# Cross-attention, rotary self-attention and top-two mixture-of-experts over 2048 tokens

A Trainium2 kernel in Tile, and a series of changes to it. Each change is traced through the code, then its result is given.

The kernel handles 2048 tokens as 16 tiles of 128 rows, and `tile_of(T)` is a software pipeline: it forms cross-attention scores for tile T while tiles T - 1 to T - 3 go through output, self-attention and routing. TensorE multiplies into PSUM, ScalarE does exponentials and copies, VectorE does reductions, 32-wide transposes and elementwise work, and GpSimd does small elementwise work and the indirect DMAs. `r_chosen` picks two of eight experts per token, and `r_placed` scatters each 265-float row of `xr` twice into the DRAM buffer `routed`, which has a region of `CAP` = 2048 rows per expert. Blocks later load 128 consecutive rows of `routed`, run one expert and scatter into `out`. Several steps are generators, advanced one piece at a time between other instructions; semaphores derived from the tracked reads and writes order the engines and DMAs.

## The inputs

The reference program's inputs, by name, type and shape:

~~~text
x: float32 [64, 32, 256]
ctx_512: float32 [64, 257, 128]
L0_xattn_Wq: float32 [256, 1024]
L0_xattn_Wk: float32 [128, 1024]
L0_xattn_Wv: float32 [128, 1024]
L0_xattn_Wo: float32 [1024, 256]
L0_xattn_bo: float32 [256]
L0_attn_Wq: float32 [256, 256]
L0_attn_bq: float32 [256]
L0_attn_Wk: float32 [256, 256]
L0_attn_bk: float32 [256]
L0_attn_Wv: float32 [256, 256]
L0_attn_bv: float32 [256]
L0_attn_Wo: float32 [256, 256]
L0_attn_bo: float32 [256]
L0_attn_nrope_freq: float32 [1]
L0_ffn_Wr: float32 [8, 256]
L0_ffn_br: float32 [8]
L0_ffn_Wl1: float32 [8, 256, 1024]
L0_ffn_bl1: float32 [8, 1024]
L0_ffn_Wl2: float32 [8, 512, 256]
L0_ffn_bl2: float32 [8, 256]
L0_ffn_biases_N: float32 [8]
~~~

## The kernel

This version passes the check below. Parts that the changes do not touch are left out, as marked.

~~~python
import math
from contextlib import ExitStack
import concourse.bass as bass
import concourse.tile as tile
from concourse import mybir
from concourse.masks import make_identity
from concourse._compat import with_exitstack
FP = mybir.dt.float32
U32 = mybir.dt.uint32
AF = mybir.ActivationFunctionType
ALU = mybir.AluOpType
AX = mybir.AxisListType
PSUM = bass.MemoryType.PSUM
PE = mybir.EngineType.PE
SP = mybir.EngineType.SP
DVE = mybir.EngineType.DVE
ACT = mybir.EngineType.Activation
POOL = mybir.EngineType.Pool
P = 128
D = 256
TOK = 2048
NT = TOK // P
SEQ = 32
NB = 64
KVD = 128
M = 257
MC = 2
ML = MC * P
XH = 16
HD = 64
AH = 4
NE = 8
HID = 512
CAP = TOK
RW = D + NE + 1
NBK = (2 * TOK) // P + NE - 1
# ... lines 37 to 39 left out
WBUF = 3
EARLY = 12
EARLY_TILE = 9
SURE = 34 - EARLY
MOST = NBK - EARLY
EPS = 1e-5
BASE = 10000.0
MIN_L = 1.0 - 17 / 100.0
SDT_L = (BASE - MIN_L * BASE) * 2.0
ANGLE = 2.0 * math.pi / (SEQ - 1)
QK_SCALE = HD**-0.5
# ... lines 51 to 75 left out
):
    nc = tc.nc
    ctx.enter_context(tc.manual_schedule(engines={SP, PE}))
    const = ctx.enter_context(tc.tile_pool(name="const", bufs=1))
    def load(dst, src):
        nc.sync.dma_start(out=dst, in_=src)
    def later(dst, src):
        nc.gpsimd.dma_start(out=dst, in_=src)
    ident = const.tile([P, P], FP, name="ident")
    make_identity(nc, ident)
    minus_half = const.tile([P, 1], FP, name="minus_half")
    nc.gpsimd.memset(minus_half, -0.5)
    zero = const.tile([P, 1], FP, name="zero")
    nc.gpsimd.memset(zero, 0.0)
    wv_sb = const.tile([P, XH * HD], FP, name="wv_sb")
    wo_sb = const.tile([P, XH // 2, D], FP, name="wo_sb")
    xbo_bc = const.tile([P, D], FP, name="xbo_bc")
    last_sb = const.tile([P, NB], FP, name="last_sb")
    awqkv_sb = const.tile([P, 2, 3 * D], FP, name="awqkv_sb")
    awo_sb = const.tile([P, 2, D], FP, name="awo_sb")
    abqkv_bc = const.tile([P, 3 * D], FP, name="abqkv_bc")
    abo_bc = const.tile([P, D], FP, name="abo_bc")
    wr_bc = const.tile([P, NE, D], FP, name="wr_bc")
    br_bc = const.tile([P, NE], FP, name="br_bc")
    bn_bc = const.tile([P, NE], FP, name="bn_bc")
    base = const.tile([P, 1], FP, name="base")
    cos = const.tile([P, 1, 16], FP, name="cos")
    sin = const.tile([P, 1, 16], FP, name="sin")
    def iota(shape, pattern, start, by_partition, name):
        it = const.tile([P] + shape, FP, name=name)
        nc.gpsimd.iota(
            it,
            pattern,
            base=start,
            channel_multiplier=by_partition,
            allow_small_or_imprecise_dtypes=True,
        )
        return it
# ... lines 114 to 116 left out
    seen = const.tile([P, NE], FP, name="seen")
    tbe = ctx.enter_context(tc.tile_pool(name="tbe", bufs=1, side="right"))
    q0 = ctx.enter_context(tc.tile_pool(name="q0", bufs=1, side="right"))
    xp_ = ctx.enter_context(tc.tile_pool(name="xs", bufs=6))
    scoring = ExitStack()
    ps_s = scoring.enter_context(tc.tile_pool(name="ps_s", bufs=2, space=PSUM, side="right"))
    kp = scoring.enter_context(tc.tile_pool(name="k", bufs=2, side="right"))
    qp = scoring.enter_context(tc.tile_pool(name="q", bufs=2, side="right"))
    pp = scoring.enter_context(tc.tile_pool(name="p", bufs=2, side="right"))
    wqk_sb = q0.tile([P, 2 * XH * HD + XH // 2 * KVD], FP, tag="big", name="wqk_sb")
    wq_sb = wqk_sb[:, : 2 * XH * HD].rearrange("p (c k) -> p c k", c=2)
    wk_sb = wqk_sb[:, 2 * XH * HD :].rearrange("p (c k) -> p c k", k=KVD)
    class Table:
        def __init__(self, pool, n, done, name):
            self.n = n
            self.done = None
            self.other = pool.tile([P, n], FP, name=f"{name}_other")
            nc.gpsimd.memset(self.other, 1.0)
            self.pieces = self.formed(pool, n, done, name)
        def formed(self, pool, n, done, name):
            def small(shape, what, dt=FP):
                return pool.tile([P] + shape, dt, name=f"{name}_{what}")
            def over_blocks(op, a, b, what):
                by = small([n, NE], what + "_by")
                nc.vector.tensor_tensor(by, a, b, op)
                total = small([n, 1], what)
                nc.vector.tensor_reduce(total, by, AX.X, ALU.add)
                return by, total
# ... lines 145 to 197 left out
            yield
            def differ(a, b, part):
                lo, hi = eb[:, a : b - 1, 0], eb[:, a + 1 : b, 0]
                dst = self.other[:, a + 1 : b]
                if part:
                    lo, hi = eb[:, a:b, 0], eb[:, a:b, 0]
                    lo = lo.rearrange("p (q j) -> p q j", j=part)[:, :, :-1]
                    hi = hi.rearrange("p (q j) -> p q j", j=part)[:, :, 1:]
                    dst = self.other[:, a:b].rearrange("p (q j) -> p q j", j=part)[:, :, 1:]
                nc.vector.tensor_tensor(dst, hi, lo, ALU.not_equal)
# ... lines 208 to 242 left out
        def number(self, k, i, most):
            return nc.values_load(
                self.meta[0:1, k, i : i + 1],
                engines=[SP],
                min_val=0,
                max_val=most,
                skip_runtime_bounds_check_because="formed from counts that bound it",
            )
    attn = ExitStack()
    with attn:
        ps_g = attn.enter_context(tc.tile_pool(name="ps_g", bufs=4, space=PSUM))
        vp = attn.enter_context(tc.tile_pool(name="v", bufs=2))
        ptp = attn.enter_context(tc.tile_pool(name="pt", bufs=2))
        t2p = attn.enter_context(tc.tile_pool(name="t2", bufs=2))
        wk = attn.enter_context(tc.tile_pool(name="wk", bufs=2))
        w1 = attn.enter_context(tc.tile_pool(name="w1", bufs=1))
        sm = attn.enter_context(tc.tile_pool(name="sm", bufs=4))
        xs, kvs = {}, {}
        def load_x(t):
            xs[t] = xp_.tile([P, D], FP, tag="x", name=f"x{t}")
            load(xs[t], x[t * P : (t + 1) * P, :])
        def load_keys(t):
            kvT = kp.tile([P, Q4, M], FP, tag="kvT", name=f"kvT{t}")
            load(kvT, ctx_t[:, Q4 * t : Q4 * t + Q4, :])
            kvs[t] = [kvT, None]
        def load_values(t):
            kvA = vp.tile([P, Q4, MC, KVD], FP, tag="kvA", name=f"kvA{t}")
            load(kvA, ctx_a[:, Q4 * t : Q4 * t + Q4, :, :])
            kvs[t][1] = kvA
# ... lines 272 to 288 left out
        def gtile(shape, name):
            return ps_g.tile(shape, FP, tag="g", name=name)
        moments = {}
        def moments_of(t, name):
            st = sm.tile([P, 6], FP, tag="st", name=f"st{name}{t}")
            mv = sm.tile([P, 2], FP, tag="mv", name=f"mv{name}{t}")
            nc.vector.bn_stats(st, xs[t])
            nc.vector.bn_aggr(mv, st)
            ve = sm.tile([P, 1], FP, tag="ve", name=f"ve{name}{t}")
            nc.vector.tensor_scalar(ve, mv[:, 1:2], EPS, None, ALU.add)
            rstd = sm.tile([P, 1], FP, tag="rstd", name=f"rstd{name}{t}")
            nc.gpsimd.tensor_tensor(rstd, ve, minus_half, ALU.pow)
            moments[name, t] = mv, rstd
        def normed(t, name, xn=None):
            if (name, t) not in moments:
                moments_of(t, name)
            mv, rstd = moments.pop((name, t))
            if xn is None:
                xn = w1.tile([P, D], FP, tag="xn" + name, name=f"xn{name}{t}")
            nc.vector.tensor_scalar(xn, xs[t], mv[:, 0:1], rstd, ALU.subtract, ALU.mult)
            return xn
        def transposed(dst, src, n, name):
            pt = gtile([P, n, P], f"tr{name}")
            for k in range(n):
                nc.tensor.transpose(pt[:, k, :], src[:, k * P : (k + 1) * P], ident)
            nc.scalar.copy(dst, pt)
        xqT, q1, queries = {}, {}, {}
        normed_q = {}
        def q_norm(t):
            normed_q[t] = normed(t, "q")
        def q_turn(t):
            xqT[t] = q0.tile([P, 2, P], FP, tag="xqT", name=f"xqT{t}")
            transposed(xqT[t], normed_q.pop(t), 2, f"q{t}")
            q1[t] = q0.tile([P, XH // 2, P], FP, tag="q1", name=f"q1{t}")
            queries[t] = qp.tile([P, Q4, XH, SEQ], FP, tag="q", name=f"q{t}")
# ... lines 324 to 336 left out
        def q_products(t, half):
# ... lines 338 to 348 left out
            return pq
        def q_copies(t, half, pq, both=False):
            for r in range(2):
                dst = queries[t].rearrange("p b (c r) n -> p r c b n", r=2)
                copy = nc.vector.tensor_copy if both and r else nc.scalar.copy
                copy(
                    dst[:, r, 4 * half : 4 * half + 4, :, :],
                    pq[r].rearrange("p c (b n) -> p c b n", n=SEQ),
                )
        def q_second(t, half, both=False):
            q_copies(t, half, q_products(t, half), both)
        probs, sums, turned, moved = {}, {}, {}, {}
        raw = {}
        def scores(s, half):
            products(s, half)
            exponentials(s, half)
        def products(s, half):
            t, b = divmod(s, Q4)
            if b == 0 and half == 0:
                probs[t] = pp.tile([P, Q4, Q4, M], FP, tag="pr", name=f"pr{t}")
                sums[t] = sm.tile([P, Q4, Q4], FP, tag="sums", name=f"sums{t}")
            if s % 2 == 0 and half == 0:
                turned[s // 2] = ptp.tile([P, Q4, 2, MC, P], FP, tag="pt", name=f"pt{s}")
            qb = queries[t][:, b, :, :].rearrange("p h n -> p (h n)")
            pss = ps_s.tile([P, 2, 512], FP, tag="s", name=f"s{s}_{half}")
# ... lines 374 to 379 left out
            nmx = sm.tile([P, 2], FP, tag="nmx", name=f"nmx{s}_{half}")
            nc.vector.tensor_reduce(nmx, pss[:, :, :M], AX.X, ALU.max, negate=True)
            raw[s, half] = pss, nmx
        def exponentials(s, half):
            t, b = divmod(s, Q4)
            pss, nmx = raw.pop((s, half))
            for i in range(2):
                g = 2 * half + i
                nc.scalar.activation(
                    probs[t][:, b, g, :], pss[:, i, :M], AF.Exp, bias=nmx[:, i : i + 1],
                    accum_out=sums[t][:, b, g : g + 1],
                )
        def turn(s, half):
            turn_one(s, half, 0)
            turn_one(s, half, 1)
        def turn_one(s, half, i):
            t, b = divmod(s, Q4)
            pt = turned[s // 2][:, :, s % 2].rearrange("p q c (g n) -> p g c q n", n=SEQ)
            g = 2 * half + i
            nc.vector.transpose(
                pt[:, g],
                probs[t][:, b, g, :ML].rearrange("p (c j k) -> p c j k", k=32, j=Q4),
            )
        def move(k, shared=False, apart=False):
            moved[k] = t2p.tile([P, Q4, 2, MC, P], FP, tag="t2", name=f"t2_{k}")
# ... lines 405 to 415 left out
        spread = [w1.tile([P, Q4 + 1, 32], FP, tag=f"spread{i}", name=f"spread{i}") for i in range(2)]
        for sp in spread:
            nc.gpsimd.memset(sp, 0.0)
        u_ring = [w1.tile([P, D], FP, tag=f"u{i}", name=f"u{i}") for i in range(3)]
# ... lines 420 to 422 left out
        def ended(t):
# ... lines 424 to 432 left out
            ends[t] = wk.tile([P, Q4 + 1, SEQ], FP, tag="end", name=f"end{t}")
            nc.vector.transpose(ends[t], sp)
            load(inv_d[t].rearrange("h (k n) -> (h k) n", n=SEQ), ends[t][:, Q4, :])
        def load_scales(t, load=load):
            scales[t] = w1.tile([P, 2, XH * SEQ], FP, tag="scale", name=f"scale{t}")
            for r in range(2):
                load(
                    scales[t][r * HD : (r + 1) * HD],
                    inv_d[t]
                    .rearrange("(c r) x -> r c x", r=2)[r, :, : XH * SEQ]
                    .partition_broadcast(HD),
                )
        def load_last(t, load=load):
            for h4 in range(Q4):
                load(
                    u_ring[t % 3][h4 * 32 : h4 * 32 + 16, :],
                    u_last[h4, 16 * t : 16 * t + 16, :],
                )
        mixed = {}
        def mix(s):
            t, b = divmod(s, Q4)
            if b == 0:
                mixed[t] = w1.tile([P, XH, Q4, SEQ], FP, tag="cT", name=f"cT{t}")
            pa = gtile([P, XH * SEQ], f"pa{s}")
            for c in range(MC):
                nc.tensor.matmul(
                    pa,
                    kvs[t][1][:, b, c, :],
                    moved[s // 2][:, :, s % 2, c, :],
                    start=(c == 0),
                    stop=(c == MC - 1),
                )
            nc.scalar.copy(
                mixed[t][:, :, b, :].rearrange("p (g q) n -> p q g n", q=Q4),
                pa.rearrange("p (q g n) -> p q g n", q=Q4, n=SEQ),
            )
        values = {}
        def v_heads(t, par):
            v_scaled(t, par, v_products(t, par))
        def v_products(t, par):
            if par == 0:
                values[t] = w1.tile([P, XH // 2, P], FP, tag="vT", name=f"vT{t}")
# ... lines 475 to 486 left out
        def v_scaled(t, par, pv):
            nc.vector.tensor_tensor(
                values[t].rearrange("p (g c) (b n) -> p c g b n", c=2, n=SEQ)[:, par],
                pv.rearrange("p g (b n) -> p g b n", n=SEQ),
                scales[t][:, par, :].rearrange("p (b g n) -> p g b n", g=Q4, n=SEQ),
                ALU.mult,
            )
        def biased(t, name, bias):
            xb = wk.tile([P, D], FP, tag="xb", name=f"{name}xb{t}")
            nc.gpsimd.tensor_tensor(xb, xs[t], bias, ALU.add)
            return xb
        def x_out(t, xb=None):
            x_summed(t, x_products(t), xb or biased(t, "", xbo_bc))
# ... lines 500 to 513 left out
        def x_summed(t, po, xb):
            nc.vector.tensor_tensor(xs[t], po, xb, ALU.add)
        diag = [w1.tile([P, AH, P], FP, tag=f"diag{i}", name=f"diag{i}") for i in range(2)]
# ... lines 517 to 519 left out
        def a_norm(t):
            sa[t] = {"xn": normed(t, "s")}
        def a_turn(t):
            sa[t]["xT"] = w1.tile([P, 2, P], FP, tag="xaT", name=f"xaT{t}")
            transposed(sa[t]["xT"], sa[t]["xn"], 2, f"s{t}")
        def a_qkv(t):
            xaT = sa[t]["xT"]
            qkv = sa[t]["qkv"] = w1.tile([P, 3 * D], FP, tag="qkv", name=f"qkv{t}")
            for lo, hi in ((0, 512), (512, 768)):
                pq = gtile([P, hi - lo], f"pqkv{t}_{lo}")
                for k in range(2):
                    nc.tensor.matmul(
                        pq, xaT[:, k, :], awqkv_sb[:, k, lo:hi], start=(k == 0), stop=(k == 1)
                    )
                nc.vector.tensor_tensor(qkv[:, lo:hi], pq, abqkv_bc[:, lo:hi], ALU.add)
            heads = qkv[:, : 2 * D].rearrange("p (h d) -> p h d", d=HD)
            x1, x2 = heads[:, :, 32:48], heads[:, :, 48:64]
            cb, sb = cos.to_broadcast([P, 2 * AH, 16]), sin.to_broadcast([P, 2 * AH, 16])
            x1s = w1.tile([P, 2 * AH, 16], FP, tag="x1s", name=f"x1s{t}")
            x2s = w1.tile([P, 2 * AH, 16], FP, tag="x2s", name=f"x2s{t}")
            nc.gpsimd.tensor_tensor(x2s, x2, sb, ALU.mult)
            nc.gpsimd.tensor_tensor(x1s, x1, sb, ALU.mult)
            nc.gpsimd.tensor_tensor(x1, x1, cb, ALU.mult)
            nc.gpsimd.tensor_tensor(x2, x2, cb, ALU.mult)
            nc.gpsimd.tensor_tensor(x1, x1, x2s, ALU.subtract)
            nc.gpsimd.tensor_tensor(x2, x2, x1s, ALU.add)
        def a_heads(t):
            qkT = sa[t]["qkT"] = w1.tile([P, 4, P], FP, tag="qkT", name=f"qkT{t}")
            transposed(qkT, sa[t]["qkv"], 4, f"qk{t}")
        def a_scores(t):
            for _ in a_soft(t):
                pass
        def a_soft(t, among_scores=False):
            qkT = sa[t]["qkT"]
            pr = wk.tile([P, AH, SEQ], FP, tag="apr", name=f"apr{t}")
            nmx = sm.tile([P, 2, 2], FP, tag="amx", name=f"amx{t}")
            asum = sm.tile([P, AH, 1], FP, tag="asums", name=f"asums{t}")
            tiles = []
            if among_scores:
                both = ps_s.tile([P, 2, 512], FP, tag="s", name=f"pss{t}")
            for par in range(2):
                if among_scores:
                    pss = both[:, par, : 2 * SEQ].rearrange("p (h n) -> p h n", n=SEQ)
                else:
                    pss = gtile([P, 2, SEQ], f"pss{t}_{par}")
                tiles.append(pss)
                r = par * HD
                for hh in range(2):
                    for b in range(4):
                        nc.tensor.matmul(
                            pss[b * SEQ : (b + 1) * SEQ, hh, :],
                            qkT[r : r + HD, hh, b * SEQ : (b + 1) * SEQ],
                            qkT[r : r + HD, 2 + hh, b * SEQ : (b + 1) * SEQ],
                            start=True,
                            stop=True,
                        )
            yield
            for par in range(2):
                nc.vector.tensor_reduce(nmx[:, par, :], tiles[par], AX.X, ALU.max, negate=True)
            for par in range(2):
                for hh in range(2):
                    a = 2 * par + hh
                    nc.scalar.activation(
                        pr[:, a, :], tiles[par][:, hh, :], AF.Exp,
                        bias=nmx[:, par, hh : hh + 1], accum_out=asum[:, a, :],
                    )
            yield
            inv = sm.tile([P, AH, 1], FP, tag="ainv", name=f"ainv{t}")
            nc.vector.reciprocal(inv, asum)
            nc.vector.tensor_tensor(pr, pr, inv.to_broadcast([P, AH, SEQ]), ALU.mult)
            yield
            dg = diag[t % 2]
            for b in range(4):
                r = slice(b * SEQ, (b + 1) * SEQ)
                nc.vector.transpose(dg[r, :, r], pr[r, :, :])
        def a_mix(t):
            pot = gtile([P, 2, P], f"pot{t}")
            dg, qkv = diag[t % 2], sa[t]["qkv"]
            for h in range(AH):
                par, hh = h % 2, h // 2
                nc.tensor.matmul(
                    pot[par * HD : (par + 1) * HD, hh, :],
                    qkv[:, 2 * D + h * HD : 2 * D + (h + 1) * HD],
                    dg[:, par * 2 + hh, :],
                    start=True,
                    stop=True,
                )
            sa[t]["oT"] = w1.tile([P, 2, P], FP, tag="oT", name=f"oT{t}")
            nc.scalar.copy(sa[t]["oT"], pot)
        def a_out(t, xb=None):
            oT = sa[t]["oT"]
            if xb is None:
                xb = biased(t, "a", abo_bc)
            po = gtile([P, D], f"apo{t}")
            for k in range(2):
                nc.tensor.matmul(po, oT[:, k, :], awo_sb[:, k, :], start=(k == 0), stop=(k == 1))
            nc.vector.tensor_tensor(xs[t], po, xb, ALU.add)
        rt = {}
        def r_norm(t, store=True):
            if store:
                load(out[t * P : (t + 1) * P, :], xs[t])
            r_rows(t)
        def r_rows(t):
            xr = wk.tile([P, RW], FP, tag="xr", name=f"xr{t}")
            normed(t, "r", xr[:, 0:D])
            nc.gpsimd.tensor_copy(xr[:, RW - 1 : RW], token[:, t : t + 1])
            rt[t] = {"xr": xr}
        def r_choose(t):
            for _ in r_chosen(t):
                pass
        def r_chosen(t):
            xr = rt[t]["xr"]
            sc = sm.tile([P, NE], FP, tag="rsc", name=f"rsc{t}")
            for e in range(NE):
                part = w1.tile([P, D], FP, tag="part", name=f"part{t}_{e}")
                nc.vector.tensor_tensor_reduce(
                    part, xr[:, 0:D], wr_bc[:, e, :], 1.0, br_bc[:, e : e + 1],
                    ALU.mult, ALU.add, sc[:, e : e + 1],
                )
                yield
            nmx = sm.tile([P, 1], FP, tag="rnmx", name=f"rnmx{t}")
            nc.vector.tensor_reduce(nmx, sc, AX.X, ALU.max, negate=True)
            ex = sm.tile([P, NE], FP, tag="rex", name=f"rex{t}")
            nc.scalar.activation(ex, sc, AF.Exp, bias=nmx)
            sel = sm.tile([P, NE], FP, tag="rsel", name=f"rsel{t}")
            nc.vector.tensor_tensor(sel, sc, bn_bc, ALU.add)
            top = sm.tile([P, 8], FP, tag="rtop", name=f"rtop{t}")
            nc.vector.max(top, sel)
            yield
            idx = sm.tile([P, 8], U32, tag="ridx", name=f"ridx{t}")
            nc.vector.max_index(idx, top, sel)
            idf = sm.tile([P, 2, 1], FP, tag="ridf", name=f"ridf{t}")
            nc.vector.tensor_copy(idf[:, :, 0], idx[:, 0:2])
            yield
            two = rt[t]["two"] = sm.tile([P, 2, NE], FP, tag="rtwo", name=f"rtwo{t}")
            nc.vector.tensor_tensor(two, expert_id2, idf.to_broadcast([P, 2, NE]), ALU.is_equal)
            both = rt[t]["both"] = sm.tile([P, NE], FP, tag="rboth", name=f"rboth{t}")
            nc.vector.tensor_tensor(both, two[:, 0, :], two[:, 1, :], ALU.add)
            yield
            nc.vector.tensor_tensor(ex, ex, both, ALU.mult)
            tot = sm.tile([P, 1], FP, tag="rtot", name=f"rtot{t}")
            nc.vector.tensor_reduce(tot, ex, AX.X, ALU.add)
            yield
            inv = sm.tile([P, 1], FP, tag="rinv", name=f"rinv{t}")
            nc.vector.reciprocal(inv, tot)
            nc.vector.tensor_scalar(xr[:, D : D + NE], ex, inv, None, ALU.mult)
        def r_place(t):
            for _ in r_placed(t):
                pass
        def r_placed(t):
            xr, two, both = rt[t]["xr"], rt[t]["two"], rt[t]["both"]
            pk = gtile([P, NE], f"pkk{t}")
            nc.tensor.matmul(pk, before, both, start=True, stop=False)
            nc.tensor.matmul(pk, ones, seen, start=False, stop=True)
            yield
            at = sm.tile([P, 1, NE], FP, tag="rat", name=f"rat{t}")
            nc.vector.tensor_tensor(at[:, 0, :], pk, region[:, 0, :], ALU.add)
            nc.vector.tensor_tensor(seen, seen, both, ALU.add)
            nc.vector.tensor_tensor(two, two, at.to_broadcast([P, 2, NE]), ALU.mult)
            yield
            slot = sm.tile([P, 2], FP, tag="rslot", name=f"rslot{t}")
            nc.vector.tensor_reduce(slot, two, AX.X, ALU.add)
            slots = sm.tile([P, 2], U32, tag="rslots", name=f"rslots{t}")
            nc.vector.tensor_copy(slots, slot)
            yield
            for k in range(2):
                nc.gpsimd.indirect_dma_start(
                    out=routed[:, :],
                    out_offset=bass.IndirectOffsetOnAxis(ap=slots[:, k : k + 1], axis=0),
                    in_=xr,
                    in_offset=None,
                )
            rt.pop(t), sa.pop(t)
        def constants():
            ones = const.tile([P, P], FP, name="ones")
            nc.gpsimd.memset(ones, 1.0)
            before = iota([P], [[1, P]], 0, -1, "before")
            region = iota([1, NE], [[0, 1], [CAP, NE]], 0, 0, "region")
# ... lines 698 to 703 left out
            minus_spare = iota([1], [[0, 1]], -TOK, -1, "minus_spare")
            token = iota([NT], [[P, NT]], 0, 1, "token")
            nc.gpsimd.memset(seen, 0.0)
            nc.gpsimd.memset(none, 0.0)
            return ones, before, region, expert_id2, upto, blk, blk_expert, blk1, row, minus_spare, token
        def compared():
            nc.vector.tensor_scalar(before, before, 0.0, None, ALU.is_gt)
            nc.vector.tensor_scalar(upto, upto, 0.0, None, ALU.is_ge)
        def rope_table():
            rp = attn.enter_context(tc.tile_pool(name="rope", bufs=1))
            pos = rp.tile([P, 1], FP, name="pos")
            for s in range(P // SEQ):
                nc.gpsimd.iota(
                    pos[s * SEQ : (s + 1) * SEQ, :],
                    [[0, 1]],
                    base=0,
                    channel_multiplier=1,
                    allow_small_or_imprecise_dtypes=True,
                )
            expo = rp.tile([P, 16], FP, name="expo")
            nc.gpsimd.iota(
                expo, [[-1, 16]], base=0, channel_multiplier=0, allow_small_or_imprecise_dtypes=True
            )
            expo16 = rp.tile([P, 16], FP, name="expo16")
            nc.vector.tensor_scalar(expo16, expo, 1.0 / 16.0, None, ALU.mult)
            sig = rp.tile([P, 1], FP, name="sig")
            nc.scalar.activation(sig, base, AF.Exp, bias=zero, scale=-1.0)
            nc.vector.tensor_scalar(sig, sig, 1.0, None, ALU.add)
            nc.vector.reciprocal(sig, sig)
            base2 = rp.tile([P, 1], FP, name="base2")
            nc.vector.tensor_scalar(base2, sig, SDT_L, MIN_L * BASE, ALU.mult, ALU.add)
            base16 = rp.tile([P, 16], FP, name="base16")
            nc.vector.tensor_copy(base16, base2.to_broadcast([P, 16]))
            inv_freq = rp.tile([P, 16], FP, name="inv_freq")
            nc.gpsimd.tensor_tensor(inv_freq, base16, expo16, ALU.pow)
            yield
            ang = rp.tile([P, 16], FP, name="ang")
            nc.vector.tensor_scalar(ang, inv_freq, pos, ANGLE, ALU.mult, ALU.mult)
            s4 = rp.tile([P, 16], FP, name="s4")
            c4 = rp.tile([P, 16], FP, name="c4")
            nc.vector.tensor_scalar(ang, ang, 0.25, None, ALU.mult)
            sq = rp.tile([P, 16], FP, name="sq")
            nc.vector.tensor_mul(sq, ang, ang)
            both = ((s4, 15), (c4, 14))
            for dst, n in both:
                nc.vector.tensor_scalar(dst, sq, -1.0 / (n * (n - 1)), None, ALU.mult)
            for k in range(2, 14, 2):
                if k % 4 == 2:
                    yield
                for dst, n in both:
                    nc.vector.scalar_tensor_tensor(dst, dst, 1.0, sq, ALU.add, ALU.mult)
                for dst, n in both:
                    m = n - k
                    nc.vector.tensor_scalar(dst, dst, -1.0 / (m * (m - 1)), None, ALU.mult)
            yield
            for dst, n in both:
                nc.vector.tensor_scalar(dst, dst, 1.0, None, ALU.add)
            nc.vector.tensor_mul(s4, s4, ang)
            s2 = rp.tile([P, 16], FP, name="s2")
            c2 = rp.tile([P, 16], FP, name="c2")
# ... lines 764 to 770 left out
        def last_values():
            pvl = gtile([P, XH // 2, NB], "pvl")
            for c in range(XH // 2):
                nc.tensor.matmul(
                    pvl[:, c, :], wv_sb[:, c * P : (c + 1) * P], last_sb, start=True, stop=True
                )
            last["v"] = w1.tile([P, XH // 2, NB], FP, tag="vT", name="vl")
            nc.scalar.copy(last["v"], pvl)
        def last_outs(g2):
            pu = [gtile([P, 2, D], f"pu{g2}_{r}") for r in range(2)]
            for i in range(2):
                for par in range(2):
                    c = 2 * (2 * g2 + i) + par
                    for r in range(2):
                        nc.tensor.matmul(
                            pu[r][par * NB : (par + 1) * NB, i, :],
                            last["v"][r * HD : (r + 1) * HD, c, :],
                            wo_sb[r * HD : (r + 1) * HD, c, :],
                            start=True,
                            stop=True,
                        )
            for r in range(2):
                us = w1.tile([P, 2, D], FP, tag=("qkv", "qkT")[r], name=f"us{g2}_{r}")
                (nc.scalar.copy if r else nc.vector.tensor_copy)(us, pu[r])
                for par in range(2):
                    nc.gpsimd.dma_start(
                        out=u_last[2 * par + r].rearrange("(s g) d -> s g d", g=Q4)[
                            :, 2 * g2 : 2 * g2 + 2, :
# ... lines 799 to 801 left out
        def late_weights():
            nc.scalar.dma_start(out=awo_sb, in_=awo.rearrange("(c p) k -> p c k", p=P))
            nc.scalar.dma_start(out=abo_bc, in_=abo.partition_broadcast(P))
            nc.scalar.dma_start(out=wr_bc, in_=wr.partition_broadcast(P))
            nc.scalar.dma_start(out=br_bc, in_=br.partition_broadcast(P))
            nc.scalar.dma_start(out=bn_bc, in_=bias_n.partition_broadcast(P))
        def scaled_weights():
            nc.scalar.mul(awqkv_sb[:, :, :D], awqkv_sb[:, :, :D], QK_SCALE)
            nc.scalar.mul(abqkv_bc[:, :D], abqkv_bc[:, :D], QK_SCALE)
        none = const.tile([P, 1, RW], FP, name="none")
        def fills():
            rows = routed.rearrange("(e c) w -> c e w", c=CAP)[:P]
            later(rows, none.to_broadcast([P, NE, RW]))
            later(out[TOK : TOK + P, :], none[:, 0, :D])
        NS = 4 * NT
        def has(t):
            return 0 <= t < NT
        with tc.manual_schedule(engines={DVE, ACT, POOL}):
# ... lines 820 to 864 left out
            turn(3, 1)
            move(1, True)
            load_values(1)
            q_turn(2)
# ... lines 869 to 889 left out
            turn(5, 1)
            move(2, True)
            mix(2)
            mix(3)
# ... lines 894 to 911 left out
        class Block:
            def __init__(self, table, i, buffer, psum):
                self.table, self.i, self.buffer, self.psum = table, i, buffer, psum
                self.place = None
                self.name = f"{len(made)}"
                made.append(self)
            def gathered(self, into=None):
                if into is None:
                    into = xp.tile([P, RW], FP, tag="xg", bufs=EARLY - 4, name=f"xg{self.name}")
                self.xg = into
                at = self.table.number(0, self.i, NE * CAP - P)
                load(self.xg, routed[bass.ds(at, P), :])
            def weights(self, k):
                if k == 0:
                    self.which = self.table.number(1, self.i, NE - 1)
                    self.fresh = self.table.number(2, self.i, 1)
                nc.sync.dma_start(
                    out=buffers[self.buffer][k],
                    in_=(wall1, wall2)[k][bass.ds(self.which * P, P), :],
                    cond=self.fresh > 0,
                )
            def bank(self, shape, tag, name):
                if self.psum is None:
                    return gtile(shape, f"{name}{self.name}")
                return self.psum.tile(
                    shape, FP, tag=tag, bufs=2 if tag == "y" else 1, name=f"{name}{self.name}"
                )
            def part(self, pool, shape, tag, lo, bufs=None):
                if self.place is not None:
                    a = self.place[:, lo : lo + math.prod(shape)]
                    return a.rearrange("p (j n) -> p j n", n=shape[1]) if len(shape) > 1 else a
                return pools[pool].tile([P] + shape, FP, tag=tag, bufs=bufs, name=f"{tag}{self.name}")
            def prepared(self):
                pt = self.bank([P, 2, P], "y", "pxT")
                for k in range(2):
                    nc.tensor.transpose(pt[:, k, :], self.xg[:, k * P : (k + 1) * P], ident)
                self.xT = self.part("xp", [2, P], "bxT", 0)
                nc.scalar.copy(self.xT, pt)
            def gated(self):
                tb, i, xg = self.table, self.i, self.xg
                gates = self.part("xp", [NE], "gates", 6 * D)
                nc.vector.tensor_tensor(gates, xg[:, D : D + NE], tb.mine[:, i, :], ALU.mult)
                nc.vector.tensor_reduce(tb.gate[:, i : i + 1], gates, AX.X, ALU.add)
                if tb.valid is None:
                    nc.vector.tensor_copy(tb.to[:, i : i + 1], xg[:, RW - 1 : RW])
                else:
# ... lines 958 to 967 left out
                        nc.tensor.matmul(
                            self.h[:, j, :], w[:, lo : lo + P], self.xT[:, k, :],
                            start=(k == 0), stop=(k == 1),
                        )
            def activated(self, half):
                w = buffers[self.buffer][0]
                if half == 0:
                    self.sa = self.part("gp", [4, P], "sa", D)
                    for j in range(4):
                        nc.scalar.activation(
                            self.sa[:, j, :], self.h[:, j, :], AF.Silu,
                            bias=w[:, B1 + j : B1 + j + 1],
                        )
                else:
                    self.g = self.part("gp", [4, P], "g", 3 * D)
                    for j in range(4):
                        nc.vector.scalar_tensor_tensor(
                            self.g[:, j, :], self.h[:, j, :], w[:, B1 + 4 + j : B1 + 5 + j],
                            self.sa[:, j, :], ALU.add, ALU.mult,
                        )
                    self.gated()
            def hidden(self, half):
                self.first_products(half)
                self.activated(half)
            def second_products(self):
                w = buffers[self.buffer][1]
                self.py = self.bank([P, D], "y", "py")
                for j in range(4):
                    nc.tensor.matmul(
                        self.py, self.g[:, j, :], w[:, j * D : (j + 1) * D],
                        start=(j == 0), stop=(j == 3),
                    )
            def scattered(self):
                tb, i, w = self.table, self.i, buffers[self.buffer][1]
                y = self.part("gp", [D], "y", 5 * D, bufs=4)
                nc.vector.tensor_scalar(
                    y, w[:, 4 * D : 5 * D], tb.gate[:, i : i + 1], None, ALU.mult
# ... lines 1005 to 1007 left out
                )
                nc.gpsimd.indirect_dma_start(
                    out=out[:, :],
                    out_offset=bass.IndirectOffsetOnAxis(ap=tb.to[:, i : i + 1], axis=0),
# ... lines 1012 to 1015 left out
            def combined(self):
                self.second_products()
                self.scattered()
        def first_expert(early):
            for _ in early.pieces:
                pass
            both = q0.tile([P, W1LEN + W2LEN], FP, tag="big", name="wbuf0")
            buffers.append((both[:, :W1LEN], both[:, W1LEN:]))
            order = ((0, 0), (0, 1), (1, 0), (2, 0), (0, 2), (1, 1), (2, 1), (0, 3), (1, 2))
            order += ((2, 2), (1, 3), (2, 3))
            blocks = [Block(early, q * (EARLY // WBUF) + j, q, None) for q, j in order]
            rows = q0.tile([P, 3, RW], FP, tag="q1", name="rows")
            blocks[0].gathered(q0.tile([P, RW], FP, tag="xqT", name="row0"))
# ... lines 1029 to 1033 left out
        def tile_of(T):
            z, a, o, n = T - 3, T - 2, T - 1, T + 1
            s = Q4 * T
            def do(step, t, *more):
                return step(t, *more) if has(t) else None
            def step(pieces, k=1):
                for _ in range(k):
                    if pieces:
                        next(pieces, None)
            def table():
                if begun:
                    step(begun[0].pieces)
            do(load_scales, o)
            do(load_last, o)
            lone = T == NT - 1
            if lone:
                block, follower = first_blocks[:2]
                block.place = qp.tile([P, Q4, XH, SEQ], FP, tag="q", name="place0").rearrange(
# ... lines 1052 to 1055 left out
            if T == 2:
                q_norm(n)
            scores(s, 0)
            do(a_out, z)
            do(q_turn, n)
            while held:
                step(held.pop())
            if lone:
                block.prepared()
            turn_one(s, 0, 0)
            table()
            turn_one(s, 0, 1)
            if has(z):
# ... lines 1069 to 1111 left out
            if lone:
                block.second_products()
            soft = a_soft(a, True)
            step(soft)
            step(choice, 2)
# ... lines 1117 to 1131 left out
            do(load_values, n)
            if T == NT - 2:
                first_blocks.extend(first_expert(begun[0]))
            xb = biased(o, "", xbo_bc)
# ... lines 1136 to 1148 left out
            scores(s + 3, 1)
            place = do(r_placed, z)
            step(place)
            po = x_products(o)
            turn_one(s + 3, 0, 0)
            step(place)
            turn_one(s + 3, 0, 1)
            step(place)
            turn_one(s + 3, 1, 0)
            table()
            turn_one(s + 3, 1, 1)
            if T < NT - 2:
                step(place)
            else:
                held.append(place)
            ended(T)
            left = move(s // 2 + 1, False, lone)
            do(q_norm, n + 1)
            x_summed(o, po, xb)
            mix(s)
            a_norm(o)
            for dst, src in left:
                later(dst, src)
            if T == EARLY_TILE + 3:
                begun.append(Table(tbe, EARLY, None, "te"))
        begun, first_blocks, held = [], [], []
        ctx.enter_context(tc.manual_schedule(engines={DVE, ACT, POOL}))
        for T in range(2, NT):
            tile_of(T)
        early = begun[0]
        scoring.close()
        soon = ExitStack()
        with_tables = soon.enter_context(tc.tile_pool(name="tb", bufs=1, side="right"))
        wp = soon.enter_context(tc.tile_pool(name="w", bufs=1, side="right", reuse_waits="tile"))
        xp = soon.enter_context(tc.tile_pool(name="xp", bufs=3, side="right", reuse_waits="tile"))
        gp = soon.enter_context(tc.tile_pool(name="gp", bufs=2, side="right", reuse_waits="tile"))
        ps_e = soon.enter_context(tc.tile_pool(name="ps_e", bufs=1, space=PSUM, side="right"))
        buffers += [
            (
                wp.tile([P, W1LEN], FP, name=f"w1buf{i}"),
                wp.tile([P, W2LEN], FP, name=f"w2buf{i}"),
# ... lines 1190 to 1192 left out
        def steps(todo, k):
            def follower(k):
                return next((c for c in todo[k + 1 :] if c.buffer == todo[k].buffer), None)
            begin = k
            todo[k].prepared()
            yield k
            while k < len(todo):
                todo[k].hidden(0)
                yield k
                todo[k].hidden(1)
                if k + 1 < len(todo):
                    todo[k + 1].prepared()
                after = follower(k)
                if after:
                    if after.table.done is None:
                        after.gathered()
                    after.weights(0)
                yield k
                if k > begin:
                    todo[k - 1].combined()
                    before_it = follower(k - 1)
                    if before_it:
                        before_it.weights(1)
                    yield k
                k += 1
        pools.update(xp=xp, gp=gp)
        L = NT - 1
        xb = biased(L - 2, "a", abo_bc)
        next(held.pop(), None)
        load_scales(L, later)
        load_last(L, later)
        for b in first_blocks[1:]:
            b.psum = ps_e
        for b in first_blocks[2:4]:
            b.weights(0)
# ... lines 1228 to 1232 left out
        def fill(n=1):
            for _ in range(n):
                next(pieces, None)
        def step(of, n=1):
            for _ in range(n):
                next(of, None)
        fill(2)
        a_turn(L - 1)
        fill()
        a_qkv(L - 1)
        a_out(L - 2, xb)
        mix(NS - 3)
        r_norm(L - 2, False)
        choice = r_chosen(L - 2)
# ... lines 1247 to 1293 left out
        step(soft)
        place = r_placed(L - 1)
        step(place)
        step(soft)
        step(place, 9)
        step(soft, 9)
        fill()
# ... lines 1301 to 1319 left out
        for k, _ in enumerate(final.pieces):
            if k in (3, 6, 9):
                fill()
        for t in range(L - 2, NT):
            later(out[t * P : (t + 1) * P, :], xs[t])
    with soon:
        wp2 = ctx.enter_context(tc.tile_pool(name="w2", bufs=1, reuse_waits="tile"))
        ps_f = ctx.enter_context(tc.tile_pool(name="ps_f", bufs=1, space=PSUM))
        buffers += [
            (
                wp2.tile([P, W1LEN], FP, name=f"w1buf{WBUF + i}"),
                wp2.tile([P, W2LEN], FP, name=f"w2buf{WBUF + i}"),
# ... lines 1332 to 1347 left out
        sure[0].weights(1)
        next(pieces)
        next(pieces)
        for b in sure[1:WBUF]:
# ... lines 1352 to 1399 left out
def kernel(**inputs):
# ... lines 1401 to 1405 left out
    def by_row(name, n):
        w = a[f"L0_ffn_{name}"].reshape(NE, n, P, -1)
        return w.transpose(0, 2, 1, 3).reshape(NE * P, -1)
# ... lines 1409 to 1433 left out
    for name, v in laid.items():
        v = np.ascontiguousarray(v)
        arrays[f"in_{name}"] = v
        args.append(
            nc.dram_tensor(
# ... lines 1439 to 1441 left out
    args.append(nc.dram_tensor("out_x", (TOK + P, D), FP, kind="ExternalOutput").ap())
# ... lines 1443 to 1447 left out
~~~

## The check

Each version is built for the chip and then run in the instruction-level simulator with its race detector on. The run must end, and the outputs must be finite and agree with the reference within bounds. A version can fail by a data race (a PSUM bank conflict among them), a semaphore race, a deadlock, NaN or inf, wrong values, a read of memory that it has not written, or a refusal by the build. The simulator fills memory that was never written with NaN and refuses most reads of bytes that still belong to an earlier tile. Tile gives a tile its slot at its first write; tiles of one tag take their slots in the order in which the code first writes them, while other ready work may be reordered; a deadlock over slots is found when the kernel is built.

## Change 1, to the kernel above

This one passes the check and is taken as given; some later changes start from it.

~~~diff
--- before.py
+++ after.py
@@ -637,10 +637,6 @@
                     ALU.mult, ALU.add, sc[:, e : e + 1],
                 )
                 yield
-            nmx = sm.tile([P, 1], FP, tag="rnmx", name=f"rnmx{t}")
-            nc.vector.tensor_reduce(nmx, sc, AX.X, ALU.max, negate=True)
-            ex = sm.tile([P, NE], FP, tag="rex", name=f"rex{t}")
-            nc.scalar.activation(ex, sc, AF.Exp, bias=nmx)
             sel = sm.tile([P, NE], FP, tag="rsel", name=f"rsel{t}")
             nc.vector.tensor_tensor(sel, sc, bn_bc, ALU.add)
             top = sm.tile([P, 8], FP, tag="rtop", name=f"rtop{t}")
@@ -656,13 +652,17 @@
             both = rt[t]["both"] = sm.tile([P, NE], FP, tag="rboth", name=f"rboth{t}")
             nc.vector.tensor_tensor(both, two[:, 0, :], two[:, 1, :], ALU.add)
             yield
-            nc.vector.tensor_tensor(ex, ex, both, ALU.mult)
-            tot = sm.tile([P, 1], FP, tag="rtot", name=f"rtot{t}")
-            nc.vector.tensor_reduce(tot, ex, AX.X, ALU.add)
-            yield
-            inv = sm.tile([P, 1], FP, tag="rinv", name=f"rinv{t}")
-            nc.vector.reciprocal(inv, tot)
-            nc.vector.tensor_scalar(xr[:, D : D + NE], ex, inv, None, ALU.mult)
+            held_back = sm.tile([P, NE], FP, tag="rhalf", name=f"rhalf{t}")
+            half = sm.tile([P, 1], FP, tag="rsum", name=f"rsum{t}")
+            nc.vector.tensor_tensor_reduce(
+                held_back, sc, both, -0.5, 0.0, ALU.mult, ALU.add, half
+            )
+            yield
+            ex = sm.tile([P, NE], FP, tag="rex", name=f"rex{t}")
+            nc.scalar.activation(ex, sc, AF.Tanh, bias=half)
+            yield
+            nc.vector.tensor_scalar(ex, ex, 0.5, 0.5, ALU.mult, ALU.add)
+            nc.vector.tensor_tensor(xr[:, D : D + NE], ex, both, ALU.mult)
         def r_place(t):
             for _ in r_placed(t):
                 pass
@@ -683,6 +683,8 @@
             nc.vector.tensor_copy(slots, slot)
             yield
             for k in range(2):
+                if k:
+                    yield
                 nc.gpsimd.indirect_dma_start(
                     out=routed[:, :],
                     out_offset=bass.IndirectOffsetOnAxis(ap=slots[:, k : k + 1], axis=0),
@@ -971,7 +973,22 @@
                         )
             def activated(self, half):
                 w = buffers[self.buffer][0]
-                if half == 0:
+                if half == 0 and self.place is not None:
+                    self.sa = self.part("gp", [4, P], "sa", D)
+                    b = self.part("gp", [4], "hb", 7 * D)
+                    nc.gpsimd.tensor_scalar(b, w[:, B1 : B1 + 4], 0.5, None, ALU.mult)
+                    for j in range(4):
+                        nc.scalar.activation(
+                            self.sa[:, j, :], self.h[:, j, :], AF.Tanh,
+                            bias=b[:, j : j + 1], scale=0.5,
+                        )
+                    nc.vector.tensor_scalar(self.sa, self.sa, 0.5, 0.5, ALU.mult, ALU.add)
+                    for j in range(4):
+                        nc.vector.scalar_tensor_tensor(
+                            self.sa[:, j, :], self.h[:, j, :], w[:, B1 + j : B1 + j + 1],
+                            self.sa[:, j, :], ALU.add, ALU.mult,
+                        )
+                elif half == 0:
                     self.sa = self.part("gp", [4, P], "sa", D)
                     for j in range(4):
                         nc.scalar.activation(
@@ -1059,7 +1076,7 @@
             do(a_out, z)
             do(q_turn, n)
             while held:
-                step(held.pop())
+                step(held.pop(), 2)
             if lone:
                 block.prepared()
             turn_one(s, 0, 0)
@@ -1167,6 +1184,8 @@
             x_summed(o, po, xb)
             mix(s)
             a_norm(o)
+            if T < NT - 2:
+                step(place)
             for dst, src in left:
                 later(dst, src)
             if T == EARLY_TILE + 3:
@@ -1218,7 +1237,8 @@
         pools.update(xp=xp, gp=gp)
         L = NT - 1
         xb = biased(L - 2, "a", abo_bc)
-        next(held.pop(), None)
+        waiting = held.pop()
+        next(waiting, None)
         load_scales(L, later)
         load_last(L, later)
         for b in first_blocks[1:]:
@@ -1237,6 +1257,7 @@
             for _ in range(n):
                 next(of, None)
         fill(2)
+        step(waiting)
         a_turn(L - 1)
         fill()
         a_qkv(L - 1)
~~~

## Change 2, on top of change 1

~~~diff
--- before.py
+++ after.py
@@ -683,8 +683,6 @@
             nc.vector.tensor_copy(slots, slot)
             yield
             for k in range(2):
-                if k:
-                    yield
                 nc.gpsimd.indirect_dma_start(
                     out=routed[:, :],
                     out_offset=bass.IndirectOffsetOnAxis(ap=slots[:, k : k + 1], axis=0),
~~~

The change removes the yield between the two indirect scatters of `r_placed`, so that one piece issues both, while all callers keep their number of steps. Two things are to be checked: whether a step of an already finished `place` or `waiting` returns without effect, and whether `xr` and `slots` are complete and `rt` and `sa` no longer needed when the joined piece runs.

Without the inner yield `r_placed` has four pieces, while the printed callers make five steps or more. These are four around the `turn_one` calls plus one after `a_norm(o)`, or three and `step(held.pop(), 2)`, or three, `next(waiting, None)` and `step(waiting)`, or ten for `r_placed(L - 1)`. Both definitions of `step` advance by `next(..., None)`, as does the line for `waiting`. A finished generator returns None there, so the fifth and any later step issues nothing, and the fourth has issued both scatters.

`nc.vector.tensor_copy(slots, slot)` in piece three writes both columns of `slots`. In the version it starts from, the scatter of column 0 stands at this same fourth step and copies all 265 columns of `xr`; column 1 copies the same bytes, so `xr` is equally complete. The two target rows lie in regions of different experts and do not overlap.

`r_placed` holds `xr`, `two` and `both` as locals. The key popped is T - 3, whose `a_out` ran at the head of the tile, while `a_norm(o)` sets `sa` for T - 1. Nothing is popped too soon.

Verdict: it passes the check.

Result: the version passed the check.

## Change 3, on top of change 1

~~~diff
--- before.py
+++ after.py
@@ -973,22 +973,7 @@
                         )
             def activated(self, half):
                 w = buffers[self.buffer][0]
-                if half == 0 and self.place is not None:
-                    self.sa = self.part("gp", [4, P], "sa", D)
-                    b = self.part("gp", [4], "hb", 7 * D)
-                    nc.gpsimd.tensor_scalar(b, w[:, B1 : B1 + 4], 0.5, None, ALU.mult)
-                    for j in range(4):
-                        nc.scalar.activation(
-                            self.sa[:, j, :], self.h[:, j, :], AF.Tanh,
-                            bias=b[:, j : j + 1], scale=0.5,
-                        )
-                    nc.vector.tensor_scalar(self.sa, self.sa, 0.5, 0.5, ALU.mult, ALU.add)
-                    for j in range(4):
-                        nc.vector.scalar_tensor_tensor(
-                            self.sa[:, j, :], self.h[:, j, :], w[:, B1 + j : B1 + j + 1],
-                            self.sa[:, j, :], ALU.add, ALU.mult,
-                        )
-                elif half == 0:
+                if half == 0:
                     self.sa = self.part("gp", [4, P], "sa", D)
                     for j in range(4):
                         nc.scalar.activation(
~~~

The change removes the Tanh branch of `activated`, so that blocks with a `place` also compute `self.sa` by the Silu activation with its bias from `w`. Two things are to be checked: whether Silu of `self.h` plus the `B1` columns gives the value that the removed operations gave, and whether `self.sa` in `place` is fully written before the second half of `activated` reads it.

The removed branch has ScalarE form tanh(0.5 · h + 0.5 · b), with b from `w[:, B1 : B1 + 4]`. VectorE turns that into 0.5 · tanh + 0.5, which is the sigmoid of h + b, and multiplies it by h + b. The remaining branch issues `AF.Silu` on `self.h[:, j, :]` with `bias=w[:, B1 + j : B1 + j + 1]` and no scale. The Trainium skill, in "ScalarE: Activation LUTs", gives an ACTIVATE as func(scale · in + bias), so the output is Silu of h + b, the same product.

For a placed block, `self.part("gp", [4, P], "sa", D)` is `place[:, 256:768]`, seen as 4 × 128. The four activations write 128 columns each, 512 together, which leaves none unwritten. The other half reads `self.sa`, an attribute that the half 0 call sets, so it follows that call, and the tracked read after write makes VectorE wait for ScalarE. It writes `g` from 3 * D, columns 768 to 1279, clear of `sa`. The columns at 7 * D lose their writer and reader together.

Verdict: it passes the check.

Result: the version passed the check.

## Change 4, on top of change 3

~~~diff
--- before.py
+++ after.py
@@ -637,6 +637,10 @@
                     ALU.mult, ALU.add, sc[:, e : e + 1],
                 )
                 yield
+            nmx = sm.tile([P, 1], FP, tag="rnmx", name=f"rnmx{t}")
+            nc.vector.tensor_reduce(nmx, sc, AX.X, ALU.max, negate=True)
+            ex = sm.tile([P, NE], FP, tag="rex", name=f"rex{t}")
+            nc.scalar.activation(ex, sc, AF.Exp, bias=nmx)
             sel = sm.tile([P, NE], FP, tag="rsel", name=f"rsel{t}")
             nc.vector.tensor_tensor(sel, sc, bn_bc, ALU.add)
             top = sm.tile([P, 8], FP, tag="rtop", name=f"rtop{t}")
@@ -1061,7 +1065,7 @@
             do(a_out, z)
             do(q_turn, n)
             while held:
-                step(held.pop(), 2)
+                step(held.pop())
             if lone:
                 block.prepared()
             turn_one(s, 0, 0)
@@ -1222,8 +1226,7 @@
         pools.update(xp=xp, gp=gp)
         L = NT - 1
         xb = biased(L - 2, "a", abo_bc)
-        waiting = held.pop()
-        next(waiting, None)
+        next(held.pop(), None)
         load_scales(L, later)
         load_last(L, later)
         for b in first_blocks[1:]:
@@ -1242,7 +1245,6 @@
             for _ in range(n):
                 next(of, None)
         fill(2)
-        step(waiting)
         a_turn(L - 1)
         fill()
         a_qkv(L - 1)
~~~

The change adds a maximum and an Exp into a first `ex` in `r_chosen`, ahead of the Tanh `ex`, and advances each generator popped from `held` by one step. Two things are to be checked: whether two `rex` tiles per call get slots in `sm` and the gates use the Tanh one, and whether one step takes a held `r_placed` through both scatters.

Pool `sm` has `bufs=4`, and one call of `r_chosen` now first-writes two tiles of tag `rex`: the Exp activation's and the Tanh activation's. The first has no reader, so it is free after its one write, and a call keeps only the second busy. `ex = sm.tile(...)` rebinds the name before the Tanh, so `nc.vector.tensor_scalar(ex, ex, 0.5, 0.5, ...)` and the product into `xr` use the Tanh tile. This place holds.

`r_placed` has five pieces here, the scatters being four and five. T = 3 to 13 still make five steps through the `step(place)` after `a_norm(o)`. T = 14 and T = 15 append their places after three. `step(held.pop())` and `next(held.pop(), None)` then give each one step, the scatter of `slots[:, 0:1]`, and drop it.

Tiles 11 and 12 thus leave 2 × 128 = 256 second rows unwritten, though piece two counted them in `seen`. Before them 11 × 256 = 2816 rows average 352 per region, beyond the 128 of `fills`. `load(self.xg, routed[bass.ds(at, P), :])` reads those holes as NaN.

Verdict: it produces NaN or inf.

Result: the version produced NaN or inf.

~~~text
NonfiniteError: routed_87 has 6095 nan elements, 17.96875%
~~~
